# A change to a kernel

A Trainium2 kernel in raw Bass. Each change is traced through the code before it is run; then its result is given, and at the end why.

## The inputs

From the reference program:

~~~python
kernel_name = 'mk_xattn_ffn_d2_seqx_r4_788ec7'
~~~

The reference program's inputs, by name, type and shape:

~~~text
x: float32 [32, 128, 512]
ctx_2048: float32 [32, 128, 512]
L0_xattn_w: float32 [512]
L0_xattn_u: float32 [512]
L0_ffn_Wa: float32 [512, 1536]
L0_ffn_Wp: float32 [512, 512]
L0_ffn_w_std: float32 [16]
L0_ffn_w_rec: float32 [16]
L1_xattn_Wi: float32 [1536, 16]
L1_xattn_bi: float32 [16]
L1_xattn_Wf: float32 [1536, 16]
L1_xattn_bf: float32 [16]
L1_xattn_ln_scale: float32 [512]
L1_ffn_gate_w: float32 [512, 32]
L1_ffn_w_gate: float32 [32, 512, 192]
L1_ffn_w_up: float32 [32, 512, 192]
L1_ffn_w_down: float32 [32, 192, 512]
~~~

## The kernel

This version passes the check below. Parts that the changes do not touch are left out, as marked.

~~~python
from contextlib import ExitStack
import concourse.bass as bass
# ... lines 3 to 8 stand in the diff
P = 128
NEG = -1.0e30
K_SHIFT = 16.0
U_CAP = 70.0
def build(nc, x, ctx_in, w, u, Wa, Wp, w_std, w_rec, Wi, bi, Wf, bf, ln_scale, gate_w, w_gate, w_up,
          w_down, out, NB=None, NE=None):
    B, T, D = x.shape
    H = w_std.shape[0]
    R = 8
    DH = D // H
    DS = DH - R
    KC = D // P
    E = gate_w.shape[1]
    INTER = w_gate.shape[2]
    I2 = INTER - P
    CAP = 2 * (B * T * 8 // E)
    assert T == P and H == 16 and DH == 32 and KC == 4 and E == 32 and INTER == 192
# ... lines 26 to 40 stand in the diff
            ident = sb("ident", [P, P])
            identb = sb("identb", [P, P], BF16)
            onesf = sb("onesf", [P, P])
            onesb = sb("onesb", [P, P], BF16)
# ... lines 45 to 99 left out
            pr = sb("pr", [P, 4, 4, T])
            pT = sb("pT", [P, 4, 4, T])
            on = sb("on", [P, D])
# ... lines 103 to 136 left out
            hw = sb("hw", [P, D])
            x3 = sb("x3", [P, D])
            zn = sb("zn", [P, D])
            zT = sb("zT", [P, KC, T])
            nmx = sb("nmx", [P, 1])
            er = sb("er", [P, E])
            top = sb("top", [P, 8])
            er2 = sb("er2", [P, E])
            sel = sb("sel", [P, E])
            selb = sb("selb", [P, E], BF16)
            selacc = sb("selacc", [P, E], BF16)
# ... lines 148 to 153 stand in the diff
            const_ready = sem("const_ready")
            tabs_ready = sem("tabs_ready")
            act_step = sem("act_step")
            dve_step = sem("dve_step")
            pool_step = sem("pool_step")
# ... lines 159 to 225 left out
            x3_go = sem("x3_go")
            x3_stored = sem("x3_stored")
# ... lines 228 to 234 stand in the diff
            sel_ready = sem("sel_ready")
# ... lines 236 to 244 stand in the diff
            def _(sp):
                sp.dma_start(wch[:, :], w.rearrange("(k p) -> p k", p=P), allow_slow_non_contiguous=True).then_inc(small_loaded, 16)
# ... lines 247 to 252 left out
                q_end, k_end, v_end, ql_end = H * DS, 2 * H * DS, 2 * H * DS + D, 2 * H * DS + D + H * R
                for k in range(KC):
                    for j, (c0, l0) in enumerate([(0, v_end), (q_end, ql_end)]):
                        sp.dma_start(wqk[:, k, j, :, 0:DS],
                                     wa_v[:, k, c0:c0 + H * DS].rearrange("p (h d) -> p h d", h=H)).then_inc(wa_loaded, 16)
                        sp.dma_start(wraw[:, (2 * k + j) * H * R:(2 * k + j + 1) * H * R],
# ... lines 259 to 264 stand in the diff
                    v_ = W_.rearrange("(j k p) n -> p j k n", j=3, p=P)
                    for k in range(KC):
                        sp.dma_start(wg[:, 0, k, c0:c0 + H], v_[:, 0, k, :]).then_inc(wg_loaded, 16)
                        sp.dma_start(wg[:, 1, k, c0:c0 + H], v_[:, 1, k, :]).then_inc(wg_loaded, 16)
                        sp.dma_start(cm[:, a, 0, k * H:(k + 1) * H], v_[:, 2, k, :]).then_inc(wg_loaded, 16)
# ... lines 270 to 273 left out
                def load(i):
                    sp.wait_ge(x_free, 1)
                    sp.sem_inc(x_free, -1)
                    sp.dma_start(xt[:, :], x[bass.ds(i, 1)].rearrange("a p d -> p (a d)")).then_inc(x_loaded, 16)
                    sp.wait_ge(ct_free, 1)
                    sp.sem_inc(ct_free, -1)
                    sp.dma_start(ct[:, :], ctx_in[bass.ds(i, 1)].rearrange("a p d -> p (a d)")).then_inc(ctx_loaded, 16)
# ... lines 281 to 287 stand in the diff
                sp.wait_ge(x_free, 1)
                sp.sem_inc(x_free, -1)
                sp.wait_ge(ct_free, 1)
                sp.sem_inc(ct_free, -1)
                store(nb - 1)
            @block.gpsimd
            def _(pool):
                pool.memset(wg[:, :, :, :], 0.0).then_inc(masks_ready, 1)
                pool.memset(ident[:, :], 0.0)
                pool.memset(onesf[:, :], 1.0)
                pool.memset(onesb[:, :], 1.0)
# ... lines 299 to 302 left out
                pool.memset(selacc[:, :], 0.0)
                pool.memset(ar[:, :], 0.0)
                pool.memset(ind[:, :, :], 0.0)
                pool.memset(bd[:, :, :, :], 0.0).then_inc(pool_step, 1)
                pool.wait_ge(pool_step, 1)
                pool.sem_inc(pool_step, -1)
                pool.memset(ar[0:H, :], 1.0)
                pool.affine_select(out=ident[:, :], in_=ident[:, :], compare_op=ALU.not_equal, fill=1.0, base=0,
                                   pattern=[[-1, P]], channel_multiplier=1)
                pool.affine_select(out=identb[:, :], in_=zerob[:, 0, :], compare_op=ALU.not_equal, fill=1.0, base=0,
                                   pattern=[[-1, P]], channel_multiplier=1)
                pool.affine_select(out=ustrict[:, :], in_=zerob[:, 0, :], compare_op=ALU.is_ge, fill=1.0, base=0,
                                   pattern=[[-1, P]], channel_multiplier=1)
                pool.affine_select(out=mask_ts[:, :, :], in_=zerob[:, :, :], compare_op=ALU.is_ge, fill=NEG, base=0,
                                   pattern=[[0, 4], [-1, P]], channel_multiplier=1)
                pool.affine_select(out=mask_st[:, :, :], in_=zerob[:, :, :], compare_op=ALU.is_ge, fill=NEG, base=0,
                                   pattern=[[0, 4], [1, P]], channel_multiplier=-1)
                pool.affine_select(out=ind[:, :, :], in_=ind[:, :, :], compare_op=ALU.not_equal, fill=1.0, base=0,
                                   pattern=[[-1, 4], [-4, 4]], channel_multiplier=1).then_inc(pool_step, 1)
                pool.wait_ge(pool_step, 1)
                pool.sem_inc(pool_step, -1)
                pool.affine_select(out=bd[32:32 + H, :, :, :], in_=bd[32:32 + H, :, :, :],
                                   compare_op=ALU.not_equal, fill=1.0, base=0,
                                   pattern=[[-1, 4], [-4, 4], [0, T]], channel_multiplier=1).then_inc(pool_step, 1)
                pool.wait_ge(pool_step, 1)
                pool.sem_inc(pool_step, -1)
                pool.iota(steps[:, :], pattern=[[1, T]], base=0, channel_multiplier=0,
# ... lines 330 to 337 stand in the diff
                    pool.wait_ge(e_ready, 1)
                    pool.sem_inc(e_ready, -1)
                    pool.tensor_tensor(gg[:, :, :], gam[:, :, :], ex[:, :, :], ALU.mult).then_inc(g_ready, 1)
                    pool.tensor_tensor(cc[:, :, :], zc[:, :, :], ex[:, :, :], ALU.mult).then_inc(c_ready, 1)
# ... lines 342 to 349 left out
                def c2():
                    pool.wait_ge(m_ready, 1)
                    pool.sem_inc(m_ready, -1)
                    pool.tensor_tensor(bd[0:H, :, :, :].rearrange("h r c t -> h (r c) t"),
                                       ind[:, :, :].rearrange("h r c -> h (r c)").unsqueeze(2).to_broadcast([H, 16, T]),
                                       ncmx[:, :].unsqueeze(1).to_broadcast([H, 16, T]), ALU.mult).then_inc(bd_ready, 1)
                def c5():
                    pool.wait_ge(hn_ready, 1)
                    pool.sem_inc(hn_ready, -1)
                    pool.tensor_tensor(hw[:, :], hn[:, :, :].rearrange("p h d -> p (h d)"), lnsc[:, :], ALU.mult).then_inc(pool_step, 1)
                    pool.wait_ge(pool_step, 1)
                    pool.sem_inc(pool_step, -1)
# ... lines 362 to 378 stand in the diff
            def _(act):
                act.preload_act_table_set("natural_log_exp_and_others")
# ... lines 381 to 385 left out
                for k in range(KC):
                    act.activation(gam[:, k, :], steps[:, :], ACT.Exp, scale=nwpos[:, k:k + 1])
# ... lines 388 to 391 left out
                act.activation(srl[:, 0:2, :], hs_[:, 0:2, :], ACT.Ln).then_inc(act_step, 1)
                act.wait_ge(act_step, 1)
                act.sem_inc(act_step, -1)
                act.activation(srl[:, 2:4, :], srl[:, 0:2, :], ACT.Exp, scale=0.5).then_inc(srs_ready, 1)
                def rstd_of(n, eps):
                    act.wait_ge((st0, st1, st2, st3)[n], 1)
                    act.sem_inc((st0, st1, st2, st3)[n], -1)
                    act.activation(lnv[n][:, :], mv[n][:, 1:2], ACT.Ln, bias=eps[:, :]).then_inc(act_step, 1)
# ... lines 400 to 454 left out
                def c2():
# ... lines 456 to 470 left out
                    act.activation(efm[:, :], fm[:, :], ACT.Exp, scale=-1.0).then_inc(efm_ready, 1)
# ... lines 472 to 477 left out
                def c5():
# ... lines 479 to 483 left out
                    act.activation(hlv[:, :], hvar[:, :], ACT.Ln, scale=1.0 / DH, bias=eps6[:, :]).then_inc(act_step, 1)
                    act.wait_ge(act_step, 1)
                    act.sem_inc(act_step, -1)
                    act.activation(hrs[:, :], hlv[:, :], ACT.Exp, scale=-0.5).then_inc(hrs_ready, 1)
                def d1(i):
# ... lines 489 to 501 stand in the diff
                a1()
                a2()
# ... lines 504 to 507 left out
                with act.Fori(1, nb) as i:
# ... lines 509 to 516 left out
                    d1(i - 1)
                    a6()
                    a7()
                c1()
                c2()
# ... lines 522 to 529 stand in the diff
                pe.sem_inc(const_ready, -1)
                def turn(bank, src, signal):
                    for c in range(4):
                        m = pe.transpose(ps[:, bank, c * P:(c + 1) * P], src(c), ident[:, :])
                    m.then_inc(signal, 1)
# ... lines 535 to 652 left out
                def d1():
                    pe.wait_ge(zn_ready, 1)
                    pe.sem_inc(zn_ready, -1)
                    turn(6, lambda c: zn[:, c * P:(c + 1) * P], zT_ps)
                    pe.wait_ge(zT_ready, 1)
                    pe.sem_inc(zT_ready, -1)
                    for k in range(KC):
                        m = pe.matmul(ps[:, 7, 0:E], zT[:, k, :], gw[:, k, :], start=(k == 0), stop=(k == KC - 1))
                    m.then_inc(rl_ps, 1)
                    pe.wait_ge(sel_ready, 1)
                    pe.sem_inc(sel_ready, -1)
                    pe.matmul(ps[:, 7, 64:64 + E], ustrict[:, :], selb[:, :], start=True, stop=False)
                    pe.matmul(ps[:, 7, 64:64 + E], onesb[:, :], selacc[:, :], start=False, stop=True).then_inc(pos_ps, 1)
# ... lines 666 to 672 left out
                with pe.Fori(1, nb):
# ... lines 674 to 680 left out
                    d1()
                    a6()
                    a7()
                c1()
                c2()
# ... lines 686 to 691 stand in the diff
                dve.sem_inc(const_ready, -1)
                dve.wait_ge(small_loaded, 64)
# ... lines 694 to 697 left out
                dve.tensor_scalar(nwpos[:, :], wch[:, :], 0.0, -1.0, ALU.max, ALU.mult)
# ... lines 699 to 701 left out
                dve.tensor_tensor(uw[:, :], uch[:, :], wpos[:, :], ALU.add).then_inc(dve_step, 1)
                dve.wait_ge(dve_step, 1)
                dve.sem_inc(dve_step, -1)
                for k in range(KC):
                    dve.tensor_scalar(zc[:, k, :], steps[:, :], nwpos[:, k:k + 1], uw[:, k:k + 1], ALU.mult, ALU.add).then_inc(dve_step, 1)
# ... lines 707 to 748 left out
                for k in range(KC):
                    low = [wraw[:, (2 * k + j) * H * R:(2 * k + j + 1) * H * R].rearrange("p (h d) -> p h d", h=H)
                           for j in range(2)]
                    m_ = srl[:, 1, :].unsqueeze(2).to_broadcast([P, H, R])
# ... lines 753 to 896 left out
                def c5():
# ... lines 898 to 908 left out
                    dve.tensor_scalar(nrm[:, :], nrm2[:, :], 1e-6, None, ALU.add).then_inc(dve_step, 1)
# ... lines 910 to 914 left out
                    dve.tensor_tensor(hh[:, :, :].rearrange("p (b h) d -> p b h d", b=2), raw[:, :, :, 0:DH],
                                      rn[:, :].rearrange("p (b h) -> p b h", b=2).unsqueeze(3).to_broadcast([P, 2, 8, DH]),
                                      ALU.mult).then_inc(dve_step, 1)
                    dve.wait_ge(dve_step, 1)
                    dve.sem_inc(dve_step, -1)
                    dve.tensor_reduce(hmu[:, :], hh[:, :, :], AX.X, ALU.add).then_inc(dve_step, 1)
                    dve.wait_ge(dve_step, 1)
                    dve.sem_inc(dve_step, -1)
                    dve.tensor_scalar(hmu2[:, :], hmu[:, :], 1.0 / DH, None, ALU.mult).then_inc(dve_step, 1)
                    dve.wait_ge(dve_step, 1)
                    dve.sem_inc(dve_step, -1)
                    dve.tensor_tensor(hc[:, :, :], hh[:, :, :], wide(hmu2, DH), ALU.subtract).then_inc(hc_ready, 1)
                    dve.wait_ge(hsq_ready, 1)
                    dve.sem_inc(hsq_ready, -1)
                    dve.tensor_reduce(hvar[:, :], hsq[:, :, :], AX.X, ALU.add).then_inc(hvar_ready, 1)
# ... lines 930 to 939 stand in the diff
                    dve.tensor_reduce(nmx[:, :], ps[:, 7, 0:E], AX.X, ALU.max, negate=True).then_inc(nmx_ready, 1)
                    dve.wait_ge(er_ready, 1)
                    dve.sem_inc(er_ready, -1)
                    dve.max(top[:, :], er[:, :]).then_inc(dve_step, 1)
                    dve.wait_ge(dve_step, 1)
                    dve.sem_inc(dve_step, -1)
                    dve.match_replace(er2[:, :], top[:, :], er[:, :], -1.0).then_inc(dve_step, 1)
                    dve.wait_ge(dve_step, 1)
                    dve.sem_inc(dve_step, -1)
                    dve.tensor_scalar(sel[:, :], er2[:, :], 0.0, None, ALU.is_lt)
                    dve.tensor_scalar(selb[:, :], er2[:, :], 0.0, None, ALU.is_lt).then_inc(sel_ready, 1)
                    dve.tensor_reduce(s8[:, :], top[:, :], AX.X, ALU.add).then_inc(dve_step, 1)
                    dve.wait_ge(dve_step, 1)
                    dve.sem_inc(dve_step, -1)
# ... lines 954 to 976 stand in the diff
                    c3()
                    a3()
# ... lines 979 to 1138 stand in the diff
def kernel(**inputs):
    import numpy as _np
# ... lines 1141 to 1145 left out
    for name in _INS:
        a = _np.ascontiguousarray(inputs[name])
        arrays[f"in_{name}_dram"] = a
        args.append(nc.dram_tensor(f"in_{name}_dram", a.shape, _mybir.dt.from_np(a.dtype), kind="ExternalInput").ap())
    out = nc.dram_tensor("out_0_dram", (32, 128, 512), _mybir.dt.float32, kind="ExternalOutput").ap()
# ... lines 1151 to 1153 left out
~~~

## The check

Each version is built for the chip and then run in the instruction-level simulator with its race detector on. The run must end, and the outputs must be finite and agree with the reference within bounds. A version can fail by a data race, a semaphore race, a deadlock, NaN or inf, wrong values, a read of memory that it has not written, or a refusal by the build. The simulator fills memory that was never written with NaN and refuses most reads of bytes that still belong to an earlier tile. The race detector takes semaphore waits and drains, with what follows from them, as order. Queue order serves between TensorE's matmuls and transposes, except in the row-tile case below; on another engine it does not order a compute instruction's write after an earlier compute instruction's read, whatever the distance. It also counts as data races, when nothing orders them, two engines on one PSUM bank and 32-partition quadrant, reads included; two matmuls from different row tiles of one tiling mode into one bank and quadrant; and two Pool instructions in which different Q7 cores both read or both write the same 16 partitions, the cores being counted from each operand's start partition. A wait on an engine's compute instruction covers its earlier compute instructions. Most reads of SBUF or PSUM bytes last written under another tensor's name are refused, padding included.

## Change 1, to the kernel above

~~~diff
--- before.py
+++ after.py
@@ -3,6 +3,8 @@
 from concourse import mybir
 F32 = mybir.dt.float32
 BF16 = mybir.dt.bfloat16
+F16 = mybir.dt.float16
+U32 = mybir.dt.uint32
 ALU = mybir.AluOpType
 ACT = mybir.ActivationFunctionType
 AX = mybir.AxisListType
@@ -26,15 +28,20 @@
     nb, ne = NB or B, NE or E
     THRESH = 0.1
     QSCALE = float(DH) ** -0.5
-    x3_d = nc.dram_tensor("x3_scratch", [B, P, D], F32, kind="Internal").ap()
-    xT_d = nc.dram_tensor("xT_scratch", [P, KC, B * T], F32, kind="Internal").ap()
+    TOK = B * T
+    GROUP = 2 * P
+    SLOTS = E * CAP
+    WSC = 256.0
+    acc_d = nc.dram_tensor("acc_scratch", [TOK + GROUP, D], F32, kind="Internal").ap()
+    z_d = nc.dram_tensor("z_scratch", [TOK + GROUP, D], F32, kind="Internal").ap()
+    slot_d = nc.dram_tensor("slot_scratch", [SLOTS + P, 2], U32, kind="Internal").ap()
     with ExitStack() as whole:
         def sem(name):
             return whole.enter_context(nc.semaphore(name))
         def sbw(name, shape, dt=F32):
             return whole.enter_context(nc.sbuf_tensor(name, shape, dt))
         ps = whole.enter_context(nc.psum_tensor("ps", [P, 8, 512], F32))
-        wc = sbw("wc", [P, B, E])
+        counts = sbw("counts", [P, E], U32)
         with ExitStack() as ctx:
             def sb(name, shape, dt=F32):
                 return ctx.enter_context(nc.sbuf_tensor(name, shape, dt))
@@ -148,6 +155,19 @@
             s8 = sb("s8", [P, 1])
             r8 = sb("r8", [P, 1])
             wsel = sb("wsel", [P, E])
+            slot1 = sb("slot1", [P, E])
+            trash = sb("trash", [P, 1])
+            tok_f = sb("tok_f", [P, 1])
+            kept = sb("kept", [P, E])
+            key = sb("key", [P, E])
+            key2 = sb("key2", [P, E])
+            keys = sb("keys", [P, 8])
+            miss = sb("miss", [P, 8])
+            slots = sb("slots", [P, 8], U32)
+            junk = sb("junk", [P, E])
+            pair = sb("pair", [P, 8, 2], U32)
+            cntf = sb("cntf", [P, E])
+            zero = sb("zero", [P, 2 * D])
             wa_loaded = sem("wa_loaded")
             wg_loaded = sem("wg_loaded")
             small_loaded = sem("small_loaded")
@@ -228,7 +248,12 @@
             zn_ready = sem("zn_ready")
             zT_ps = sem("zT_ps")
             zT_ready = sem("zT_ready")
-            zT_stored = sem("zT_stored")
+            zn_stored = sem("zn_stored")
+            scratch_set = sem("scratch_set")
+            pairs_ready = sem("pairs_ready")
+            pairs_stored = sem("pairs_stored")
+            pairs_free = sem("pairs_free")
+            cnt_ps = sem("cnt_ps")
             rl_ps = sem("rl_ps")
             nmx_ready = sem("nmx_ready")
             er_ready = sem("er_ready")
@@ -236,9 +261,11 @@
             pos_ps = sem("pos_ps")
             wts_scaled = sem("wts_scaled")
             masks_ready = sem("masks_ready")
+            zeros_ready = sem("zeros_ready")
             tab_parts = sem("tab_parts")
             scale_parts = sem("scale_parts")
             srs_ready = sem("srs_ready")
+            blank = pr[:, :, :, :].rearrange("p a b t -> p (a b t)")[:, 0:2 * SLOTS // P].bitcast(U32)
             wraw = dm[:, :, :, :].rearrange("p a b t -> p (a b t)")
             block = ctx.enter_context(nc.Block())
             @block.sync
@@ -259,6 +286,13 @@
                                      wa_v[:, k, l0:l0 + H * R]).then_inc(wa_loaded, 16)
                 sp.dma_start(wv[:, :, :], wa_v[:, :, k_end:v_end]).then_inc(wa_loaded, 16)
                 sp.dma_start(wp[:, :, :], Wp.rearrange("(k p) n -> p k n", p=P)).then_inc(wa_loaded, 16)
+                sp.wait_ge(zeros_ready, 1)
+                sp.sem_inc(zeros_ready, -1)
+                for t_ in (acc_d, z_d):
+                    sp.dma_start(t_[TOK:TOK + GROUP, :].rearrange("(p a) d -> p (a d)", p=P), zero[:, :])\
+                      .then_inc(scratch_set, 16)
+                sp.dma_start(slot_d[0:SLOTS, :].rearrange("(p s) c -> p (s c)", p=P), blank)\
+                  .then_inc(scratch_set, 16)
                 sp.wait_ge(masks_ready, 1)
                 sp.sem_inc(masks_ready, -1)
                 for a, (W_, c0) in enumerate([(Wi, 0), (Wf, 32)]):
@@ -281,7 +315,7 @@
                 def store(i):
                     sp.wait_ge(x3_go, 1)
                     sp.sem_inc(x3_go, -1)
-                    sp.dma_start(x3_d[bass.ds(i, 1)].rearrange("a p d -> p (a d)"), x3[:, :]).then_inc(x3_stored, 16)
+                    sp.dma_start(acc_d[bass.ds(i * P, P), :], x3[:, :]).then_inc(x3_stored, 16)
                 with sp.Fori(1, nb) as i:
                     load(i)
                     store(i - 1)
@@ -330,8 +364,24 @@
                           allow_small_or_imprecise_dtypes=True).then_inc(pool_step, 1)
                 pool.wait_ge(pool_step, 1)
                 pool.sem_inc(pool_step, -1)
+                pool.memset(zero[:, :], 0.0)
+                pool.memset(blank, 0).then_inc(pool_step, 1)
+                pool.wait_ge(pool_step, 1)
+                pool.sem_inc(pool_step, -1)
+                pool.iota(slot1[:, :], pattern=[[CAP, E]], base=1, channel_multiplier=0,
+                          allow_small_or_imprecise_dtypes=True)
+                pool.iota(trash[:, :], pattern=[[1, 1]], base=SLOTS + 1, channel_multiplier=1,
+                          allow_small_or_imprecise_dtypes=True)
+                pool.iota(tok_f[:, :], pattern=[[1, 1]], base=0, channel_multiplier=1,
+                          allow_small_or_imprecise_dtypes=True)
+                pool.iota(blank.bitcast(mybir.dt.int32).rearrange("p (a s c) -> p a s c", s=GROUP, c=2)[:, :, :, 0],
+                          pattern=[[0, SLOTS // P // GROUP], [1, GROUP]], base=TOK, channel_multiplier=0).then_inc(pool_step, 1)
+                pool.wait_ge(pool_step, 1)
+                pool.sem_inc(pool_step, -1)
+                pool.sem_inc(zeros_ready, 1)
                 pool.sem_inc(x3_stored, 16)
-                pool.sem_inc(zT_stored, 16)
+                pool.sem_inc(zn_stored, 16)
+                pool.sem_inc(pairs_free, 1)
                 pool.sem_inc(cd_ctx_free, 1)
                 pool.sem_inc(const_ready, 3)
                 def a3():
@@ -362,17 +412,32 @@
                     pool.wait_ge(x3_stored, 16)
                     pool.sem_inc(x3_stored, -16)
                     pool.tensor_tensor(x3[:, :], x2[:, :], hw[:, :], ALU.add).then_inc(x3_ready, 1)
+                def d1():
+                    pool.wait_ge(pairs_ready, 1)
+                    pool.sem_inc(pairs_ready, -1)
+                    for k in range(8):
+                        pool.indirect_dma_start(out=slot_d[:, :], out_offset=bass.IndirectOffsetOnAxis(ap=slots[:, k:k + 1], axis=0),
+                                                in_=pair[:, k, :], in_offset=None).then_inc(pairs_stored, 16)
                 pool.wait_ge(tabs_ready, 1)
                 pool.sem_inc(tabs_ready, -1)
+                def pairs_done(n):
+                    pool.wait_ge(pairs_stored, n * (16 * 8))
+                    pool.sem_inc(pairs_free, 1)
+                pool.wait_ge(scratch_set, 48)
+                pool.sem_inc(scratch_set, -48)
                 a3()
                 a7()
-                with pool.Fori(1, nb):
+                with pool.Fori(1, nb) as i:
                     c2()
                     a3()
                     c5()
+                    d1()
                     a7()
+                    pairs_done(i)
                 c2()
                 c5()
+                d1()
+                pairs_done(nb)
                 pool.wait_ge(x3_stored, 16)
                 pool.sem_inc(x3_stored, -16)
             @block.scalar
@@ -489,13 +554,8 @@
                     rstd_of(3, eps5)
                     act.wait_ge(zT_ps, 1)
                     act.sem_inc(zT_ps, -1)
-                    act.wait_ge(zT_stored, 16)
-                    act.sem_inc(zT_stored, -16)
-                    act.activation(zT[:, :, :].rearrange("p k t -> p (k t)"), ps[:, 6, :], ACT.Copy).then_inc(act_step, 1)
-                    act.wait_ge(act_step, 1)
-                    act.sem_inc(act_step, -1)
-                    act.sem_inc(zT_ready, 1)
-                    act.dma_start(xT_d[:, :, bass.ds(i * T, T)], zT[:, :, :]).then_inc(zT_stored, 16)
+                    act.activation(zT[:, :, :].rearrange("p k t -> p (k t)"), ps[:, 6, :], ACT.Copy).then_inc(zT_ready, 1)
+                    act.dma_start(z_d[bass.ds(i * P, P), :], zn[:, :]).then_inc(zn_stored, 16)
                     act.wait_ge(nmx_ready, 1)
                     act.sem_inc(nmx_ready, -1)
                     act.activation(er[:, :], ps[:, 7, 0:E], ACT.Exp, bias=nmx[:, :]).then_inc(er_ready, 1)
@@ -522,8 +582,6 @@
                 c3()
                 c5()
                 d1(nb - 1)
-                act.wait_ge(zT_stored, 16)
-                act.sem_inc(zT_stored, -16)
             @block.tensor
             def _(pe):
                 pe.wait_ge(const_ready, 1)
@@ -686,6 +744,9 @@
                 c3()
                 c4()
                 d1()
+                pe.wait_ge(sel_ready, 1)
+                pe.sem_inc(sel_ready, -1)
+                pe.matmul(ps[:, 7, 0:E], onesb[:, :], selacc[:, :], start=True, stop=True).then_inc(cnt_ps, 1)
             @block.vector
             def _(dve):
                 dve.wait_ge(const_ready, 1)
@@ -930,10 +991,12 @@
                     dve.wait_ge(hrs_ready, 1)
                     dve.sem_inc(hrs_ready, -1)
                     dve.tensor_tensor(hn[:, :, :], hc[:, :, :], wide(hrs, DH), ALU.mult).then_inc(hn_ready, 1)
-                def d1(i):
+                def d1():
                     dve.wait_ge(x3_ready, 1)
                     dve.sem_inc(x3_ready, -1)
                     dve.sem_inc(x3_go, 1)
+                    dve.wait_ge(zn_stored, 16)
+                    dve.sem_inc(zn_stored, -16)
                     norm(3, x3[:, :], zn[:, :], zn_ready)
                     dve.wait_ge(rl_ps, 1)
                     dve.sem_inc(rl_ps, -1)
@@ -954,23 +1017,42 @@
                     dve.reciprocal(r8[:, :], s8[:, :]).then_inc(dve_step, 1)
                     dve.wait_ge(dve_step, 1)
                     dve.sem_inc(dve_step, -1)
-                    dve.scalar_tensor_tensor(wsel[:, :], er[:, :], r8[:, :], sel[:, :], ALU.mult, ALU.mult).then_inc(dve_step, 1)
+                    dve.tensor_scalar(wsel[:, :], er[:, :], r8[:, :], 1.0 / WSC, ALU.mult, ALU.mult).then_inc(dve_step, 1)
                     dve.wait_ge(dve_step, 1)
                     dve.sem_inc(dve_step, -1)
                     dve.wait_ge(pos_ps, 1)
                     dve.sem_inc(pos_ps, -1)
-                    dve.scalar_tensor_tensor(wc[:, bass.ds(i, 1), :].rearrange("p a e -> p (a e)"), ps[:, 7, 64:64 + E],
-                                             float(CAP), wsel[:, :], ALU.is_lt, ALU.mult)
-                    dve.tensor_tensor(selacc[:, :], selacc[:, :], selb[:, :], ALU.add).then_inc(dve_step, 1)
-                    dve.wait_ge(dve_step, 1)
-                    dve.sem_inc(dve_step, -1)
+                    dve.scalar_tensor_tensor(kept[:, :], ps[:, 7, 64:64 + E], float(CAP), sel[:, :], ALU.is_lt, ALU.mult)
+                    dve.tensor_tensor(key[:, :], ps[:, 7, 64:64 + E], slot1[:, :], ALU.add).then_inc(dve_step, 1)
+                    dve.wait_ge(dve_step, 1)
+                    dve.sem_inc(dve_step, -1)
+                    dve.tensor_tensor(key2[:, :], key[:, :], kept[:, :], ALU.mult).then_inc(dve_step, 1)
+                    dve.wait_ge(dve_step, 1)
+                    dve.sem_inc(dve_step, -1)
+                    dve.tensor_tensor(selacc[:, :], selacc[:, :], selb[:, :], ALU.add)
+                    dve.max(keys[:, :], key2[:, :]).then_inc(dve_step, 1)
+                    dve.wait_ge(dve_step, 1)
+                    dve.sem_inc(dve_step, -1)
+                    dve.tensor_scalar(miss[:, :], keys[:, :], 0.0, trash[:, :], ALU.is_equal, ALU.mult).then_inc(dve_step, 1)
+                    dve.wait_ge(dve_step, 1)
+                    dve.sem_inc(dve_step, -1)
+                    dve.wait_ge(pairs_free, 1)
+                    dve.sem_inc(pairs_free, -1)
+                    dve.scalar_tensor_tensor(slots[:, :], miss[:, :], -1.0, keys[:, :], ALU.add, ALU.add)
+                    dve.tensor_copy(pair[:, :, 0], tok_f[:, :].to_broadcast([P, 8]))
+                    for k in range(8):
+                        dve.scalar_tensor_tensor(junk[:, :], key2[:, :], keys[:, k:k + 1], wsel[:, :], ALU.is_equal,
+                                                 ALU.mult, accum_out=pair[:, k, 1:2].bitcast(F32)).then_inc(dve_step, 1)
+                        dve.wait_ge(dve_step, 1)
+                        dve.sem_inc(dve_step, -1)
+                    dve.tensor_scalar(tok_f[:, :], tok_f[:, :], float(T), None, ALU.add).then_inc(pairs_ready, 1)
                 a1()
                 a3()
                 a4()
                 a5()
                 a6()
                 a7()
-                with dve.Fori(1, nb) as i:
+                with dve.Fori(1, nb):
                     c1()
                     a1()
                     c2()
@@ -979,160 +1061,294 @@
                     a4()
                     c5()
                     a5()
-                    d1(i - 1)
+                    d1()
                     a6()
                     a7()
                 c1()
                 c2()
                 c3()
                 c5()
-                d1(nb - 1)
+                d1()
+                dve.sem_inc(sel_ready, 1)
+                dve.wait_ge(cnt_ps, 1)
+                dve.sem_inc(cnt_ps, -1)
+                dve.tensor_scalar(cntf[:, :], ps[:, 7, 0:E], float(CAP), None, ALU.min).then_inc(dve_step, 1)
+                dve.wait_ge(dve_step, 1)
+                dve.sem_inc(dve_step, -1)
+                dve.tensor_copy(counts[:, :], cntf[:, :]).then_inc(dve_step, 1)
+                dve.wait_ge(dve_step, 1)
+                dve.sem_inc(dve_step, -1)
+                dve.wait_ge(zn_stored, 16)
+                dve.sem_inc(zn_stored, -16)
+                dve.wait_ge(pairs_free, 1)
+                dve.sem_inc(pairs_free, -1)
         with ExitStack() as ctx:
             def sb(name, shape, dt=F32):
                 return ctx.enter_context(nc.sbuf_tensor(name, shape, dt))
-            TOK = nb * T
-            NG = TOK // 512
-            xT = sb("xT", [P, KC, TOK])
-            acc = sb("acc", [P, nb, D])
-            wgu = sb("wgu", [P, 2, KC, 2 * INTER])
-            wd1 = sb("wd1", [P, 2, D])
-            wd2 = sb("wd2", [I2, 2, D])
-            s1 = sb("s1", [P, 2, 512])
-            s2 = sb("s2", [I2, 2, 512])
-            h1 = sb("h1", [P, 2, 512])
-            h2 = sb("h2", [I2, 2, 512])
-            wcol = sb("wcol", [P, 2, nb])
-            xT_loaded = sem("xT_loaded")
-            acc_loaded = sem("acc_loaded")
-            w_loaded0 = sem("w_loaded0")
-            w_loaded1 = sem("w_loaded1")
+            NGRP = CAP // GROUP
+            ident = sb("ident2", [P, P])
+            zero_i = sb("zero_i", [P, P])
+            wst = sb("wst", [P, KC, 2 * INTER])
+            wdst = sb("wdst", [P, 2, D])
+            wh = sb("wh", [P, 2, KC, 2 * INTER], F16)
+            wl = sb("wl", [P, 2, KC, 2 * INTER], F16)
+            dh = sb("dh", [P, 2, 2, D], F16)
+            dl = sb("dl", [P, 2, 2, D], F16)
+            meta = sb("meta", [P, 2, 2], U32)
+            meta_y = sb("meta_y", [P, 2, 2], U32)
+            xg = sb("xg", [P, 2, D])
+            xh = sb("xh", [P, KC, GROUP], F16)
+            xl = sb("xl", [P, KC, GROUP], F16)
+            s1 = sb("s1", [P, GROUP])
+            s2 = sb("s2", [I2, GROUP])
+            h1 = sb("h1", [P, GROUP])
+            h2 = sb("h2", [I2, GROUP])
+            hh1 = sb("hh1", [P, GROUP], F16)
+            hh2 = sb("hh2", [I2, GROUP], F16)
+            hl1 = sb("hl1", [P, GROUP], F16)
+            hl2 = sb("hl2", [I2, GROUP], F16)
+            y = sb("y", [P, 2, D])
+            w_loaded = sem("w_loaded")
+            w_staged = sem("w_staged")
+            wh_ready0 = sem("wh_ready0")
+            wh_ready1 = sem("wh_ready1")
             w_free0 = sem("w_free0")
             w_free1 = sem("w_free1")
-            gu_ps = sem("gu_ps")
+            meta_loaded = sem("meta_loaded")
+            meta_free = sem("meta_free")
+            meta_ready = sem("meta_ready")
+            rows_landed = sem("rows_landed")
+            rows_ready = sem("rows_ready")
+            rows_free = sem("rows_free")
+            rows_ps = sem("rows_ps")
+            xh_ready = sem("xh_ready")
+            xl_ready = sem("xl_ready")
+            gate2_ps = sem("gate2_ps")
+            gate_ps = sem("gate_ps")
+            up_ps = sem("up_ps")
             s_ready = sem("s_ready")
+            h32_ready = sem("h32_ready")
+            hh_ready = sem("hh_ready")
             h_ready = sem("h_ready")
-            o_ps2 = sem("o_ps2")
-            o_free0 = sem("o_free0")
-            o_free1 = sem("o_free1")
-            wcol_step = sem("wcol_step")
-            experts_done = sem("experts_done")
-            stored = sem("stored")
-            w_loaded = (w_loaded0, w_loaded1)
+            y_ps = sem("y_ps")
+            wy_ready = sem("wy_ready")
+            added = sem("added")
+            copied = sem("copied")
+            set_step = sem("set_step")
+            moe_step = sem("moe_step")
+            id_ready = sem("id_ready")
+            all_added = sem("all_added")
+            wh_ready = (wh_ready0, wh_ready1)
             w_free = (w_free0, w_free1)
-            o_free = (o_free0, o_free1)
             block2 = ctx.enter_context(nc.Block())
+            def pairs_of_experts(eng, expert, first=None):
+                with eng.Fori(0, ne // 2 - 1) as i:
+                    for j in range(2):
+                        expert(2 * i + j, j, True)
+                for j in range(2):
+                    expert(ne - 2 + j, j, j == 0)
+            def groups(eng, e, group):
+                n = eng.value_load(counts[0:1, bass.ds(e, 1)], min_val=0, max_val=CAP)
+                with eng.Fori(0, NGRP) as g:
+                    with eng.If(n > g * GROUP):
+                        group(e, g)
             @block2.sync
             def _(sp):
-                def load(e, j):
+                def load(e):
                     for src, c1_, c2_ in ((w_gate, 0, 2 * P), (w_up, P, 2 * P + I2)):
                         v_ = src[bass.ds(e, 1)].rearrange("a (k p) n -> p (a k) n", p=P)
-                        sp.dma_start(wgu[:, j, :, c1_:c1_ + P], v_[:, :, 0:P]).then_inc(w_loaded[j], 16)
-                        sp.dma_start(wgu[:, j, :, c2_:c2_ + I2], v_[:, :, P:INTER]).then_inc(w_loaded[j], 16)
+                        sp.dma_start(wst[:, :, c1_:c1_ + P], v_[:, :, 0:P]).then_inc(w_loaded, 16)
+                        sp.dma_start(wst[:, :, c2_:c2_ + I2], v_[:, :, P:INTER]).then_inc(w_loaded, 16)
                     v_ = w_down[bass.ds(e, 1)].rearrange("a i d -> (a i) d")
-                    sp.dma_start(wd1[:, j, :], v_[0:P, :]).then_inc(w_loaded[j], 16)
-                    sp.dma_start(wd2[:, j, :], v_[P:INTER, :]).then_inc(w_loaded[j], 16)
-                load(0, 0)
-                for k in range(KC):
-                    sp.dma_start(xT[:, k, :], xT_d[:, k, 0:TOK]).then_inc(xT_loaded, 16)
-                sp.dma_start(acc[:, :, :], x3_d[0:nb].rearrange("b p d -> p b d")).then_inc(acc_loaded, 16)
-                load(1, 1)
-                with sp.Fori(1, ne // 2) as i:
-                    for j in range(2):
-                        sp.wait_ge(w_free[j], 1)
-                        sp.sem_inc(w_free[j], -1)
-                        load(2 * i + j, j)
-                for j in range(2):
-                    sp.wait_ge(w_free[j], 1)
-                    sp.sem_inc(w_free[j], -1)
-                sp.wait_ge(experts_done, 1)
-                sp.sem_inc(experts_done, -1)
-                for g in range(8):
-                    n = nb // 8
-                    sp.dma_start(out[g * n:(g + 1) * n].rearrange("b p d -> p b d"), acc[:, g * n:(g + 1) * n, :])\
-                      .then_inc(stored, 16)
-                sp.wait_ge(stored, 16 * 8)
+                    sp.dma_start(wdst[:, 0, :], v_[0:P, :]).then_inc(w_loaded, 16)
+                    sp.dma_start(wdst[0:I2, 1, :], v_[P:INTER, :]).then_inc(w_loaded, 16)
+                def group(e, g):
+                    sp.wait_ge(meta_free, 1)
+                    sp.sem_inc(meta_free, -1)
+                    sp.dma_start(meta[:, :, :], slot_d[bass.ds(e * CAP + g * GROUP, GROUP), :].rearrange("(h p) c -> p h c", p=P))\
+                      .then_inc(meta_loaded, 16)
+                def expert(e, j, more):
+                    if more:
+                        sp.wait_ge(w_staged, 1)
+                        sp.sem_inc(w_staged, -1)
+                        load(e + 1)
+                    groups(sp, e, group)
+                load(0)
+                pairs_of_experts(sp, expert)
+                sp.wait_ge(w_staged, 1)
+                sp.sem_inc(w_staged, -1)
+                sp.wait_ge(meta_free, 1)
+                sp.sem_inc(meta_free, -1)
+                sp.wait_ge(all_added, 1)
+                sp.sem_inc(all_added, -1)
+                sp.dma_start(out.rearrange("b t d -> (b t) d"), acc_d[0:TOK, :]).then_inc(copied, 16)
+                sp.wait_ge(copied, 16)
             @block2.gpsimd
             def _(pool):
-                pass
+                n_added = pool.alloc_register("n_added")
+                n_rows = pool.alloc_register("n_rows")
+                pool.reg_mov(n_added, 0)
+                pool.reg_mov(n_rows, 0)
+                def split(j):
+                    pool.wait_ge(w_loaded, 96)
+                    pool.sem_inc(w_loaded, -96)
+                    pool.tensor_scalar(wst[:, :, :], wst[:, :, :], WSC, None, ALU.mult).then_inc(pool_step, 1)
+                    pool.wait_ge(pool_step, 1)
+                    pool.sem_inc(pool_step, -1)
+                    pool.tensor_scalar(wdst[:, 0, :], wdst[:, 0, :], WSC, None, ALU.mult).then_inc(pool_step, 1)
+                    pool.wait_ge(pool_step, 1)
+                    pool.sem_inc(pool_step, -1)
+                    pool.tensor_scalar(wdst[0:I2, 1, :], wdst[0:I2, 1, :], WSC, None, ALU.mult).then_inc(pool_step, 1)
+                    pool.wait_ge(pool_step, 1)
+                    pool.sem_inc(pool_step, -1)
+                    pool.tensor_copy(wh[:, j, :, :], wst[:, :, :])
+                    pool.tensor_copy(dh[:, j, 0, :], wdst[:, 0, :])
+                    pool.tensor_copy(dh[0:I2, j, 1, :], wdst[0:I2, 1, :]).then_inc(pool_step, 1)
+                    pool.wait_ge(pool_step, 1)
+                    pool.sem_inc(pool_step, -1)
+                    pool.tensor_tensor(wl[:, j, :, :], wst[:, :, :], wh[:, j, :, :], ALU.subtract)
+                    pool.tensor_tensor(dl[:, j, 0, :], wdst[:, 0, :], dh[:, j, 0, :], ALU.subtract)
+                    pool.tensor_tensor(dl[0:I2, j, 1, :], wdst[0:I2, 1, :], dh[0:I2, j, 1, :], ALU.subtract).then_inc(pool_step, 1)
+                    pool.wait_ge(pool_step, 1)
+                    pool.sem_inc(pool_step, -1)
+                    pool.sem_inc(wh_ready[j], 1)
+                    pool.sem_inc(w_staged, 1)
+                def add_rows():
+                    pool.wait_ge(wy_ready, 1)
+                    pool.sem_inc(wy_ready, -1)
+                    pool.reg_add(n_added, n_added, 32)
+                    added_ = pool.snap(n_added, min_val=32, max_val=32 * (E * NGRP + 1))
+                    for h in range(2):
+                        pool.indirect_dma_start(out=acc_d[:, :], out_offset=bass.IndirectOffsetOnAxis(ap=meta_y[:, h, 0:1], axis=0),
+                                                in_=y[:, h, :], in_offset=None, compute_op=ALU.add).then_inc(added, 16)
+                    pool.wait_ge(added, added_)
+                def group(e, g):
+                    pool.wait_ge(meta_loaded, 16)
+                    pool.sem_inc(meta_loaded, -16)
+                    pool.wait_ge(rows_free, 1)
+                    pool.sem_inc(rows_free, -1)
+                    pool.reg_add(n_rows, n_rows, 32)
+                    for h in range(2):
+                        pool.indirect_dma_start(out=xg[:, h, :], out_offset=None, in_=z_d[:, :],
+                                                in_offset=bass.IndirectOffsetOnAxis(ap=meta[:, h, 0:1], axis=0)).then_inc(rows_landed, 16)
+                    landed = pool.snap(n_rows, min_val=32, max_val=32 * E * NGRP)
+                    add_rows()
+                    pool.wait_ge(rows_landed, landed)
+                    pool.sem_inc(rows_ready, 1)
+                    pool.tensor_copy(meta_y[:, :, :], meta[:, :, :]).then_inc(set_step, 1)
+                    pool.wait_ge(set_step, 1)
+                    pool.sem_inc(set_step, -1)
+                    pool.sem_inc(meta_ready, 1)
+                    pool.sem_inc(meta_free, 1)
+                def expert(e, j, more):
+                    if more:
+                        pool.wait_ge(w_free[1 - j], 1)
+                        pool.sem_inc(w_free[1 - j], -1)
+                        split(1 - j)
+                    groups(pool, e, group)
+                pool.memset(zero_i[:, :], 0.0)
+                pool.memset(y[:, :, :], 0.0)
+                pool.iota(meta_y[:, :, :].bitcast(mybir.dt.int32), pattern=[[P, 2], [0, 2]], base=TOK, channel_multiplier=1).then_inc(set_step, 1)
+                pool.wait_ge(set_step, 1)
+                pool.sem_inc(set_step, -1)
+                pool.affine_select(out=ident[:, :], in_=zero_i[:, :], compare_op=ALU.not_equal, fill=1.0, base=0,
+                                   pattern=[[-1, P]], channel_multiplier=1).then_inc(id_ready, 1)
+                pool.sem_inc(wy_ready, 1)
+                pool.sem_inc(rows_free, 1)
+                pool.sem_inc(meta_free, 1)
+                pool.sem_inc(w_free[1], 1)
+                split(0)
+                pairs_of_experts(pool, expert)
+                add_rows()
+                pool.sem_inc(all_added, 1)
             @block2.tensor
             def _(pe):
-                def gate_up(g):
-                    j, n, q = g // NG, g % NG, g % 2
-                    for m_ in range(3):
-                        for k in range(KC):
-                            m = pe.matmul(ps[:, 3 * q + m_, :], wgu[:, j, k, m_ * P:(m_ + 1) * P],
-                                          xT[:, k, n * 512:(n + 1) * 512], start=(k == 0), stop=(k == KC - 1))
-                    m.then_inc(gu_ps, 1)
-                def down(g):
-                    j, q = g // NG, g % 2
-                    pe.wait_ge(h_ready, 1)
-                    pe.sem_inc(h_ready, -1)
-                    for t in range(4):
-                        pe.wait_ge(o_free[t % 2], 1)
-                        pe.sem_inc(o_free[t % 2], -1)
-                        pe.matmul(ps[:, 6 + t % 2, :], h1[:, q, t * P:(t + 1) * P], wd1[:, j, :], start=True, stop=False)
-                        pe.matmul(ps[:, 6 + t % 2, :], h2[:, q, t * P:(t + 1) * P], wd2[:, j, :], start=False, stop=True)\
-                          .then_inc(o_ps2, 1)
-                pe.sem_inc(o_free[0], 1)
-                pe.sem_inc(o_free[1], 1)
-                pe.wait_ge(xT_loaded, 16 * KC)
-                pe.sem_inc(xT_loaded, -(16 * KC))
-                with pe.Fori(0, ne // 2):
-                    pe.wait_ge(w_loaded[0], 96)
-                    pe.sem_inc(w_loaded[0], -96)
-                    gate_up(0)
-                    for g in range(2 * NG):
-                        if g == NG - 1:
-                            pe.wait_ge(w_loaded[1], 96)
-                            pe.sem_inc(w_loaded[1], -96)
-                        if g < 2 * NG - 1:
-                            gate_up(g + 1)
-                        down(g)
+                def group_of(j):
+                    def group(e, g):
+                        pe.wait_ge(rows_ready, 1)
+                        pe.sem_inc(rows_ready, -1)
+                        for h in range(2):
+                            for k in range(KC):
+                                m = pe.transpose(ps[:, h, k * P:(k + 1) * P], xg[:, h, k * P:(k + 1) * P], ident[:, :])
+                        m.then_inc(rows_ps, 1)
+                        pe.wait_ge(xl_ready, 1)
+                        pe.sem_inc(xl_ready, -1)
+                        for n, (dst, signal) in enumerate(((ps[:, 3, 0:GROUP], gate2_ps), (ps[:, 2, 0:GROUP], gate_ps),
+                                                           (ps[:, 4, 0:GROUP], up_ps))):
+                            c0 = (2 * P, 0, P)[n]
+                            for k in range(KC):
+                                w_hi, w_lo = wh[:, j, k, c0:c0 + P], wl[:, j, k, c0:c0 + P]
+                                pe.matmul(dst, w_hi, xh[:, k, :], start=(k == 0), stop=False)
+                                pe.matmul(dst, w_hi, xl[:, k, :], start=False, stop=False)
+                                m = pe.matmul(dst, w_lo, xh[:, k, :], start=False, stop=(k == KC - 1))
+                            m.then_inc(signal, 1)
+                        pe.wait_ge(h_ready, 1)
+                        pe.sem_inc(h_ready, -1)
+                        for h in range(2):
+                            o, t = ps[:, 5 + h, :], slice(h * P, h * P + P)
+                            pe.matmul(o, hh1[:, t], dh[:, j, 0, :], start=True, stop=False)
+                            pe.matmul(o, hh1[:, t], dl[:, j, 0, :], start=False, stop=False)
+                            pe.matmul(o, hl1[:, t], dh[:, j, 0, :], start=False, stop=False)
+                            pe.matmul(o, hh2[:, t], dh[0:I2, j, 1, :], start=False, stop=False)
+                            pe.matmul(o, hh2[:, t], dl[0:I2, j, 1, :], start=False, stop=False)
+                            pe.matmul(o, hl2[:, t], dh[0:I2, j, 1, :], start=False, stop=True).then_inc(y_ps, 1)
+                    return group
+                def expert(e, j, more):
+                    pe.wait_ge(wh_ready[j], 1)
+                    pe.sem_inc(wh_ready[j], -1)
+                    groups(pe, e, group_of(j))
+                    pe.drain().then_inc(w_free[j], 1)
+                pe.wait_ge(id_ready, 1)
+                pe.sem_inc(id_ready, -1)
+                pairs_of_experts(pe, expert)
             @block2.scalar
             def _(act):
-                with act.Fori(0, ne // 2):
-                    for g in range(2 * NG):
-                        q = g % 2
-                        act.wait_ge(gu_ps, 1)
-                        act.sem_inc(gu_ps, -1)
-                        act.activation(s1[:, q, :], ps[:, 3 * q, :], ACT.Silu)
-                        act.activation(s2[:, q, :], ps[0:I2, 3 * q + 2, :], ACT.Silu).then_inc(s_ready, 1)
+                def group(e, g):
+                    act.wait_ge(rows_ps, 1)
+                    act.sem_inc(rows_ps, -1)
+                    act.sem_inc(rows_free, 1)
+                    for h in range(2):
+                        a = act.activation(xh[:, :, h * P:(h + 1) * P], ps[:, h, :].rearrange("p (k t) -> p k t", k=KC), ACT.Copy)
+                    a.then_inc(xh_ready, 1)
+                    act.wait_ge(gate2_ps, 1)
+                    act.sem_inc(gate2_ps, -1)
+                    act.activation(s2[:, :], ps[0:I2, 3, 0:GROUP], ACT.Silu, scale=1.0 / WSC)
+                    act.wait_ge(gate_ps, 1)
+                    act.sem_inc(gate_ps, -1)
+                    act.activation(s1[:, :], ps[:, 2, 0:GROUP], ACT.Silu, scale=1.0 / WSC).then_inc(s_ready, 1)
+                    act.wait_ge(h32_ready, 1)
+                    act.sem_inc(h32_ready, -1)
+                    act.activation(hh1[:, :], h1[:, :], ACT.Copy)
+                    act.activation(hh2[:, :], h2[:, :], ACT.Copy).then_inc(hh_ready, 1)
+                    act.wait_ge(meta_ready, 1)
+                    act.sem_inc(meta_ready, -1)
+                    for h in range(2):
+                        act.wait_ge(y_ps, 1)
+                        act.sem_inc(y_ps, -1)
+                        a = act.activation(y[:, h, :], ps[:, 5 + h, :], ACT.Copy, scale=meta_y[:, h, 1:2].bitcast(F32))
+                    a.then_inc(wy_ready, 1)
+                pairs_of_experts(act, lambda e, j, more: groups(act, e, group))
             @block2.vector
             def _(dve):
-                def hidden(g):
-                    q = g % 2
+                def group(e, g):
+                    dve.wait_ge(xh_ready, 1)
+                    dve.sem_inc(xh_ready, -1)
+                    for h in range(2):
+                        a = dve.tensor_tensor(xl[:, :, h * P:(h + 1) * P], ps[:, h, :].rearrange("p (k t) -> p k t", k=KC),
+                                              xh[:, :, h * P:(h + 1) * P], ALU.subtract)
+                    a.then_inc(xl_ready, 1)
                     dve.wait_ge(s_ready, 1)
                     dve.sem_inc(s_ready, -1)
-                    dve.tensor_tensor(h1[:, q, :], s1[:, q, :], ps[:, 3 * q + 1, :], ALU.mult)
-                    dve.tensor_tensor(h2[:, q, :], s2[:, q, :], ps[I2:2 * I2, 3 * q + 2, :], ALU.mult).then_inc(h_ready, 1)
-                def combine(g):
-                    j, n = g // NG, g % NG
-                    for t in range(4):
-                        b = 4 * n + t
-                        dve.wait_ge(o_ps2, 1)
-                        dve.sem_inc(o_ps2, -1)
-                        a = dve.scalar_tensor_tensor(acc[:, b, :], ps[:, 6 + t % 2, :], wcol[:, j, b:b + 1], acc[:, b, :],
-                                                     ALU.mult, ALU.add)
-                        a.then_inc(o_free[t % 2], 1)
-                    if g % NG == NG - 1:
-                        dve.sem_inc(w_free[j], 1)
-                dve.wait_ge(acc_loaded, 16)
-                dve.sem_inc(acc_loaded, -16)
-                with dve.Fori(0, ne // 2) as i:
-                    for j in range(2):
-                        a = dve.tensor_copy(wcol[:, j, :], wc[:, 0:nb, bass.ds(2 * i + j, 1)].rearrange("p b e -> p (b e)"))
-                    a.then_inc(wcol_step, 1)
-                    dve.wait_ge(wcol_step, 1)
-                    dve.sem_inc(wcol_step, -1)
-                    hidden(0)
-                    for g in range(2 * NG):
-                        if g < 2 * NG - 1:
-                            hidden(g + 1)
-                        combine(g)
-                    dve.drain().then_inc(wcol_step, 1)
-                    dve.wait_ge(wcol_step, 1)
-                    dve.sem_inc(wcol_step, -1)
-                dve.drain().then_inc(experts_done, 1)
+                    dve.wait_ge(up_ps, 1)
+                    dve.sem_inc(up_ps, -1)
+                    dve.scalar_tensor_tensor(h1[:, :], ps[:, 4, 0:GROUP], 1.0 / WSC, s1[:, :], ALU.mult, ALU.mult)
+                    dve.scalar_tensor_tensor(h2[:, :], ps[I2:2 * I2, 3, 0:GROUP], 1.0 / WSC, s2[:, :], ALU.mult, ALU.mult)\
+                       .then_inc(h32_ready, 1)
+                    dve.wait_ge(hh_ready, 1)
+                    dve.sem_inc(hh_ready, -1)
+                    dve.tensor_tensor(hl1[:, :], h1[:, :], hh1[:, :], ALU.subtract)
+                    dve.tensor_tensor(hl2[:, :], h2[:, :], hh2[:, :], ALU.subtract).then_inc(h_ready, 1)
+                pairs_of_experts(dve, lambda e, j, more: groups(dve, e, group))
 _INS = ['x', 'ctx_2048', 'L0_xattn_w', 'L0_xattn_u', 'L0_ffn_Wa', 'L0_ffn_Wp', 'L0_ffn_w_std', 'L0_ffn_w_rec',
         'L1_xattn_Wi', 'L1_xattn_bi', 'L1_xattn_Wf', 'L1_xattn_bf', 'L1_xattn_ln_scale', 'L1_ffn_gate_w',
         'L1_ffn_w_gate', 'L1_ffn_w_up', 'L1_ffn_w_down']
~~~

### Trace

1. Hunks in order.
- Types F16 and U32.
- DRAM scratch: `acc_d` and `z_d` [4352, 512], `slot_d` [65664, 2]. `counts` replaces `wc`.
- Small SBUF tensors for routing, plus `zero`.
- New semaphores; `blank`, a view of `pr`.
- SP: three scratch-initialising DMAs. `store` targets `acc_d`.
- Pool: zeros and iotas, eight-scatter `d1`, `pairs_done`.
- ACT: `zT` copied without a store wait; `zn` stored to `z_d`.
- PE: a final count matmul into bank 7.
- DVE: slot keys, weights and counts.
- Block 2 rewritten: per expert, groups of 256 gathered rows, fp16 high/low matmuls in banks 2-6, accumulating scatter.

2. Constants: B=32, T=128, E=32, so CAP = 2*(4096*8/32) = 2048, TOK=4096, SLOTS=65536, NGRP=8. `blank` takes 2*65536/128 = 1024 of the 2048 words of `pr`. Its iota view is a=2, s=256, matching `[[0, 2], [1, GROUP]]`. Each aligned 256-slot group therefore holds tokens 4096..4351 once each, and weight 0 from the memset. The memset is waited on before the iota.

3. Is `pr` overwritten before SP reads `blank`? SP reads after `zeros_ready`; Pool passes `scratch_set` 48 (three DMAs of 16) only before `a3()`. The writers of `pr` stand in lines left out, so whether each depends on `a3` is not printed. The placement before the gamma products is consistent with that.

4. Is startup cyclic? Pool posts `zeros_ready` and `const_ready` before it waits for `tabs_ready` and `scratch_set`. SP issues its Wp load, waits for `zeros_ready`, then goes to masks. No printed Pool wait precedes what SP needs. Closed.

5. `zn` reuse. DVE waits `zn_stored` 16 before `norm(3, ...)`; Pool supplies the first 16. ACT issues the store after `zT_ps`, which follows `zn_ready`, and the DMA posts the next 16. There are 33 posts, 32 waits in `d1` and one at the end. Removing `zT_stored` leaves `zT` free: the next `zT_ps` is on a later PE transpose, which covers the earlier `zT` matmuls.

6. Slot arithmetic. `key` = pos + e*2048 + 1, at most 65536 for a kept row, exact in fp32. A kept key gives `slots` = key-1; a miss gives 65537+p-1 = 65536+p, inside `slot_d`'s 65664 rows. `selacc` reaches at most 32 per partition, exact in bf16. `kept` and `key` each read one PSUM operand, and the wait on `key` covers `kept`. The eight accumulations wait on `dve_step`, so `junk` and `pair` have no overlapping writes.

7. Can two of the eight unwaited scatters hit one row? Kept slots are unique by expert and position. Two misses by one token would both write row 65536+p. That needs an expert over 2048 tokens, twice the mean of 1024, and two such experts for one token. The input distribution is not printed, so this remains possible but unestablished. The rows' contents are never read: metadata loads stop at row 65535.

8. `pairs_stored` is cumulative: trip 1 waits 128, trip 16 waits 2048, trip 31 waits 3968, the tail 4096. Each wait needs all scatters issued so far, so partial increments cannot satisfy it early. `pairs_free` has 33 posts and 33 waits. Pool's `d1` comes before `a7`; DVE's `d1` comes before its `a7`, so no inversion appears.

9. Counts. DVE's extra `sel_ready` comes after the selacc update has been waited on. PE writes bank 7 columns 0:32 after DVE's bank reads finished; ACT's read ended at `er_ready`. `counts` is produced by min with 2048, converted and waited on. The final `x3_stored`, `zn_stored` and `pairs_free` waits cover every store before block 2.

10. Weights in block 2. Six DMAs give `w_loaded` 96. The columns 0:128, 128:256, 256:320 and 320:384 fill all of `wst`. `wdst` row block 1 is used only on 0:64, as loaded. Each in-place scale, copy and subtract is separated by `pool_step`.
Trips: Pool runs split(0); expert 0 takes initial `w_free[1]` and splits expert 1; expert 1 waits `w_free[0]` from PE's drain. SP stages 31 further loads, the last during expert 30, and consumes the 32nd `w_staged` at the end. PE's expert 0 needs from Pool only `rows_ready` and, through ACT, `meta_ready`, both already posted. No cycle.

11. One group. SP takes `meta_free` and loads 256 pairs. Pool waits for metadata and `rows_free`, gathers two halves, adds the previous group's rows, waits for landing, and posts `rows_ready`. Only then does it copy `meta_y` and post `meta_ready` and `meta_free`. So the previous scatter has finished with `meta_y` and `y`. The first add uses zero `y` and rows 4096+128h+p, which phase one zeroed. `added` is 32, 64, ..., at most 8224, and each wait covers both halves. An expert with no groups simply skips on all engines, since each loads the same count.

12. Do two accumulating scatters collide? The Trainium skill's DMA page warns that overlapping accumulates lose writes and that indices within one DMA must be unique. Within a group, a token occurs at most once per expert and padding rows are distinct, so the two halves name disjoint rows. The previous group's add is complete by `pool.wait_ge(added, added_)`. A row-exact detector sees no conflict.

13. PSUM. ACT reads banks 0-1, then `xh_ready`, then DVE reads them. Bank 3 is written before `gate2_ps`, bank 2 before `gate_ps`, bank 4 before `up_ps`. ACT reads bank 3 partitions 0-63 while PE writes bank 2; DVE reads 64-127 after `s_ready` and `up_ps`. ACT reads bank 5 while PE may write bank 6. The next `rows_ready` follows `wy_ready`, which ends all bank use. The PSUM page's collision rule is thus respected.

14. SBUF reuse. `xl` subtraction reads `xh` after `xh_ready`; PE waits `xl_ready`, which implies both. `h1`/`h2` reach DVE's subtract through `h32_ready` and `hh_ready`. Their next writes follow `up_ps` of the next group, after `h_ready` passed through PE. `xg` is refilled only after `rows_ps` through `rows_free`.

15. Values. Weights carry 256; Silu's scale and the up product divide it out. Down carries 256 again and `wsel` carries 1/256. Dropping only the low*low fp16 term leaves a small error. If the uint32 copy of weight bits passed through fp32, a value such as 0x3A...... would lose about 6 low bits, roughly 1e-5 relative. Either way it is small, and token numbers stay exact below 2^24.

16. Space: block one loses 4 KiB of `wc` and gains about 5 KiB; the total cannot be formed. Block two shrinks.

17. Weighing: no certain fault appears. The riskiest access is the paired accumulating scatter to `acc_d`; distinct tokens and `pool.wait_ge(added, added_)` close it. Residual risks are doubled trash rows and the hidden writers of `pr`, both data races if real. The forecast is a pass.

Verdict before the run: it passes the check (chance of passing: 73 in 100).

### Result

The version passed the check.

## Why change 1 passed

A near version failed with a semaphore race:

~~~text
SemaphoreRace: PE (I-2308) decrements semaphore 199:wh_ready0 from 1 to 0 and is not ordered after Pool (I-1992)'s wait for it >= 1, which this update can make false again: on hardware the wait may pass before that, after it, or never.
~~~

From that version to this one:

~~~diff
--- before.py
+++ after.py
@@ -14,5 +14,5 @@
 U_CAP = 70.0
 def build(nc, x, ctx_in, w, u, Wa, Wp, w_std, w_rec, Wi, bi, Wf, bf, ln_scale, gate_w, w_gate, w_up,
-          w_down, out, NB=8, NE=4):
+          w_down, out, NB=None, NE=None):
     B, T, D = x.shape
     H = w_std.shape[0]
@@ -1209,7 +1209,8 @@
                     pool.tensor_tensor(wl[:, j, :, :], wst[:, :, :], wh[:, j, :, :], ALU.subtract)
                     pool.tensor_tensor(dl[:, j, 0, :], wdst[:, 0, :], dh[:, j, 0, :], ALU.subtract)
-                    pool.tensor_tensor(dl[0:I2, j, 1, :], wdst[0:I2, 1, :], dh[0:I2, j, 1, :], ALU.subtract)\
-                        .then_inc(wh_ready[j], 1)
-                    pool.wait_ge(wh_ready[j], 1)
+                    pool.tensor_tensor(dl[0:I2, j, 1, :], wdst[0:I2, 1, :], dh[0:I2, j, 1, :], ALU.subtract).then_inc(pool_step, 1)
+                    pool.wait_ge(pool_step, 1)
+                    pool.sem_inc(pool_step, -1)
+                    pool.sem_inc(wh_ready[j], 1)
                     pool.sem_inc(w_staged, 1)
                 def add_rows():
@@ -1217,8 +1218,9 @@
                     pool.sem_inc(wy_ready, -1)
                     pool.reg_add(n_added, n_added, 32)
+                    added_ = pool.snap(n_added, min_val=32, max_val=32 * (E * NGRP + 1))
                     for h in range(2):
                         pool.indirect_dma_start(out=acc_d[:, :], out_offset=bass.IndirectOffsetOnAxis(ap=meta_y[:, h, 0:1], axis=0),
                                                 in_=y[:, h, :], in_offset=None, compute_op=ALU.add).then_inc(added, 16)
-                    pool.wait_ge(added, pool.snap(n_added, min_val=32, max_val=32 * (E * NGRP + 1)))
+                    pool.wait_ge(added, added_)
                 def group(e, g):
                     pool.wait_ge(meta_loaded, 16)
@@ -1230,6 +1232,7 @@
                         pool.indirect_dma_start(out=xg[:, h, :], out_offset=None, in_=z_d[:, :],
                                                 in_offset=bass.IndirectOffsetOnAxis(ap=meta[:, h, 0:1], axis=0)).then_inc(rows_landed, 16)
+                    landed = pool.snap(n_rows, min_val=32, max_val=32 * E * NGRP)
                     add_rows()
-                    pool.wait_ge(rows_landed, pool.snap(n_rows, min_val=32, max_val=32 * E * NGRP))
+                    pool.wait_ge(rows_landed, landed)
                     pool.sem_inc(rows_ready, 1)
                     pool.tensor_copy(meta_y[:, :, :], meta[:, :, :]).then_inc(set_step, 1)
~~~

The near version broke at the handoff of split weights from Pool to PE. Pool must know that its own subtracts have finished before it posts `w_staged`, which lets SP overwrite `wst` and `wdst`. PE waits for the split weights and consumes that signal with `pe.sem_inc(wh_ready[j], -1)`.

In the near version the last subtract incremented `wh_ready[j]` and Pool itself then ran `pool.wait_ge(wh_ready[j], 1)`. Two engines waited on one semaphore for the same increment, and PE's decrement was not ordered after Pool's wait. The message names exactly this: PE (I-2308) takes `wh_ready0` from 1 to 0 and may make Pool's wait (I-1992) false again, so Pool could miss the value and stall.

The passing version moves Pool's own completion wait to `pool_step`, which Pool also decrements, and only then issues `pool.sem_inc(wh_ready[j], 1)`. PE is the only printed waiter on `wh_ready[j]`, so its decrement threatens no other wait. Pool's wait on `pool_step` also covers the earlier subtracts into `wl` and `dl`. The rule comes from the message: a decrement must be ordered after every wait it can make false.

The diff also moves both `pool.snap` calls nearer their `reg_add` and drops `NB=8, NE=4`; the message concerns neither.

On a chip. No chip run of this version is shown, and a pass in the simulator leaves that open.

The trace in hindsight. The forecast was right. Step 10 comes nearest the deciding handoff: it says the stages are "separated by `pool_step`", but it never asks who else waits on `wh_ready`, so that handoff was closed only in part. Step 17 named the accumulating scatter as riskiest; the near version's message points to the weight handoff instead. Recounted: 33 `zn_stored` posts, waits of 128 to 4096, 8224 for `added`; these hold. Step 10 is false where it says that PE's expert 0 needs from Pool only `rows_ready` and `meta_ready`: PE also waits for `id_ready` and for `wh_ready[0]`, the deciding semaphore. Both are posted by the end of `split(0)`, so its conclusion of no cycle stands. Step 4's "No printed Pool wait precedes what SP needs" overlooks Pool's waits on `pool_step` before `zeros_ready`; they wait only for Pool's own work, so that conclusion stands too. Step 3 rested on left-out lines, step 7 on an unprinted input distribution. The pass settles that no race was reported on `pr` in this run and, for the tested inputs, on the trash rows; other inputs are not run.

To carry over. When an engine waits for its own instruction before announcing a result, check that the semaphore it waits on is not also decremented by the consumer; a private step semaphore followed by a separate increment avoids that race.
